# A change to a kernel

A Trainium2 kernel in raw Bass. Each change is traced through the code before it is run; then its result is given, and at the end why.

## The inputs

From the reference program:

~~~python
kernel_name = 'mk_perceiver_d2_seqx_r4_2c201e'
~~~

The reference program's inputs, by name, type and shape:

~~~text
x: float32 [1, 128, 256]
ctx_768: float32 [1, 12544, 192]
L0_xattn_Wq: float32 [256, 512]
L0_xattn_Wk: float32 [192, 512]
L0_xattn_Wv: float32 [192, 512]
L0_xattn_Wo: float32 [512, 256]
L0_xattn_bo: float32 [256]
L0_attn_Wq: float32 [256, 256]
L0_attn_Wk: float32 [256, 256]
L0_attn_Wv: float32 [256, 256]
L0_attn_Wo: float32 [256, 256]
L0_ffn_router_w: float32 [256, 16]
L0_ffn_router_b: float32 [16]
L0_ffn_w_gate: float32 [16, 256, 352]
L0_ffn_w_up: float32 [16, 256, 352]
L0_ffn_w_down: float32 [16, 352, 256]
L0_ffn_sw_gate: float32 [256, 352]
L0_ffn_sw_up: float32 [256, 352]
L0_ffn_sw_down: float32 [352, 256]
L1_xattn_Wq: float32 [256, 256]
L1_xattn_bq: float32 [256]
L1_xattn_Wk: float32 [192, 256]
L1_xattn_bk: float32 [256]
L1_xattn_Wv: float32 [192, 256]
L1_xattn_bv: float32 [256]
L1_xattn_Wo: float32 [256, 256]
L1_xattn_bo: float32 [256]
L1_attn_Wq: float32 [256, 256]
L1_attn_bq: float32 [256]
L1_attn_Wk: float32 [256, 256]
L1_attn_bk: float32 [256]
L1_attn_Wv: float32 [256, 256]
L1_attn_bv: float32 [256]
L1_attn_Wo: float32 [256, 256]
L1_attn_bo: float32 [256]
L1_attn_g1: float32 [256]
L1_attn_be1: float32 [256]
L1_attn_W1: float32 [256, 1024]
L1_attn_b1: float32 [1024]
L1_attn_W2: float32 [1024, 256]
L1_attn_b2: float32 [256]
L1_attn_g2: float32 [256]
L1_attn_be2: float32 [256]
L1_ffn_Wr: float32 [256, 8]
L1_ffn_W1: float32 [8, 256, 1024]
L1_ffn_b1: float32 [8, 1024]
L1_ffn_W2: float32 [8, 1024, 256]
L1_ffn_b2: float32 [8, 256]
~~~

## The kernel

This version passes the check below. Parts that the changes do not touch are left out, as marked.

~~~python
from contextlib import ExitStack
import numpy as np
import concourse.bass as bass
from concourse import mybir
F32 = mybir.dt.float32
F32R = mybir.dt.float32r
U32 = mybir.dt.uint32
BF16 = mybir.dt.bfloat16
ALU = mybir.AluOpType
ACT = mybir.ActivationFunctionType
AX = mybir.AxisListType.X
P = 128
D = 256
DK = 2
C = 192
CB = C - P
S = 12544
TILES = S // P
GT = 2
GROUPS = TILES // GT
GK = GT * P
RAW = 2 * GK
UNITS = 4
HEADS = (8, 16)
HD = (64, 16)
SLOTS = 2
# ... lines 27 to 37 left out
def xq_offsets(layer):
    inner = HEADS[layer] * HD[layer]
    nb = inner // P
    at, o = {}, 0
    for name, n in ((("wq", DK * inner), ("wk", nb * QS)) if layer == 0 else
                    (("wq", DK * 512), ("wka", D), ("wkb", D), ("bk", D), ("bv", D), ("bq", UNITS))) + (
                    ("wva", inner), ("wvb", inner), ("wo", nb * D), ("bo", D)):
        at[name] = o
        o += n
    return at, o
XQ0, XQ0W = xq_offsets(0)
XQ1, XQ1W = xq_offsets(1)
CONST = {"ident": 0, "before": 128, "causal": 256, "mask2": 384, "mask8": 386, "iota": 394, "rb": 410, "rw": 426,
         "mask4": 458, "pick": 462}
CONSTW = 464
LA = {"wq": 0, "wk": 512, "wv": 1024, "wo": 1536}
LB = {"wq": 0, "wk": 512, "wv": 1024, "wo": 1536, "wr": 2048, "bqk": 2064, "bv": 2576, "bo": 2832,
# ... lines 55 to 61 stand in the diff
        names = {}
        def sem(name):
            if name not in names:
                names[name] = stack.enter_context(nc.semaphore(name))
            return names[name]
        ps = stack.enter_context(nc.psum_tensor("ps", [P, 8, 512], F32))
        raw = [sb(f"raw{s}", [P, RAW]) for s in range(SLOTS)]
        t_ha = [sb(f"t_ha{s}", [P, GK], F32R) for s in range(SLOTS)]
        t_la = [sb(f"t_la{s}", [P, GK], F32R) for s in range(SLOTS)]
        t_b = [sb(f"t_b{s}", [P, GK], F32R) for s in range(SLOTS)]
        t_e = [sb(f"t_e{s}", [CB + 2, GK], F32R) for s in range(SLOTS)]
# ... lines 73 to 82 stand in the diff
        scr = wide[:, 2048:4096]
        half16 = scr.bitcast(BF16)
        ring = sb("ring", [P, 4 * W0])
        wa = sb("wa", [P, XQ0W])
        wx1 = sb("wx1", [P, XQ1W])
        cst = sb("cst", [P, CONSTW])
        wlb = sb("wlb", [P, LBW])
        wv_ha = sb("wv_ha", [P, 512], F32R)
        wv_la = sb("wv_la", [P, 512], F32R)
        wv_hb = sb("wv_hb", [P, 512], F32R)
        wv_lb = sb("wv_lb", [CB, 512], F32R)
        wk_ha = sb("wk_ha", [P, D], F32R)
        wk_la = sb("wk_la", [P, D], F32R)
        wk_hb = sb("wk_hb", [P, D], F32R)
        wk_he = sb("wk_he", [CB + 2, D], F32R)
        wk_le = sb("wk_le", [CB + 2, D], F32R)
        v_sb = [sb(f"v_sb{i}", [P, 512]) for i in range(2)]
        ones = sb("ones", [P, CB])
# ... lines 101 to 108 left out
        idx = sb("idx", [P, 8], U32)
        b2 = sb("b2", [E1, D])
        m_t = sb("m_t", [16, P])
# ... lines 112 to 118 stand in the diff
        BACK1 = (4, 1)
        def tile_buffer(layer, slot, j):
            return 2 * slot + j if layer == 0 else j
# ... lines 122 to 125 left out
        def unit_halves(tile, odd, rows=slice(0, CB)):
            return tile[rows, :].rearrange("p (b w k) -> p w b k", w=2, k=GK)[:, odd]
        def chain(eng, name):
            count = [0]
            def link(ins):
                count[0] += 1
                ins.then_inc(sem(name), 1)
                eng.wait_ge(sem(name), count[0])
            return link
# ... lines 135 to 140 stand in the diff
            with eng.Fori(1, GROUPS // 2) as i:
                body(2 * i, 0, False)
                body(2 * i + 1, 1, False)
            body(GROUPS - 1, 0, False)
        @block.sync
        def _(sp):
# ... lines 147 to 173 stand in the diff
        @block.gpsimd
        def _(pool):
            pool.dma_start(wlb[:, 0:2048], la_in).then_inc(sem("la_loaded"), 16)
            pool.dma_start(wx1[:], xq1_in).then_inc(sem("xq1_loaded"), 16)
            pool.dma_start(b2[:], b2_in).then_inc(sem("b2_loaded"), 16)
            def load0(e, slot):
# ... lines 180 to 196 stand in the diff
            pool.dma_start(wlb[:], lb_in).then_inc(sem("lb_loaded"), 16)
            with pool.Fori(0, 3) as i:
                for k in range(4):
# ... lines 200 to 203 left out
            pool.wait_ge(sem("down0"), E0 + 1)
            pool.dma_start(ring[:, 0:W1], ex1_in[0]).then_inc(sem("big0"), 16)
# ... lines 206 to 212 stand in the diff
            big = (ring[:, 0:W1], ring[:, W1:2 * W1], probs[:], wide[:])
            for e in range(4, E1):
                pool.wait_ge(sem("down1"), e - 3)
                pool.dma_start(big[e % 4], ex1_in[e]).then_inc(sem(f"big{e % 4}"), 16)
        @block.scalar
        def _(act):
# ... lines 219 to 221 left out
            def keep_half(layer, t, q, first):
                units, depth = UNITS1[layer], DEPTH1[layer]
                if not first:
                    act.wait_ge(sem(f"run{layer}"), t - depth + 1)
                for u in range(units):
                    act.wait_ge(sem(f"s1b_{layer}"), t * units + u + 1)
                    c = (q * units + u) * 512
                    act.copy(half16[:, c:c + 512], ps[:, back_bank(layer, q) + u, :]).then_inc(sem(f"half{layer}"), 1)
            def exps(layer, t, j, first):
                units = HEADS[layer] // 4
                if layer == 0:
# ... lines 233 to 239 stand in the diff
                    n = t * units + u
                    act.wait_ge(sem(f"s2_{layer}"), n + 1)
                    if not first:
                        act.wait_ge(sem(f"pv{layer}"), n + 1 - 2 * units)
                    act.activation(probs[:, j * 2048 + u * 512:j * 2048 + (u + 1) * 512], ps[:, s_bank[layer][u], :],
                                   ACT.Exp).then_inc(sem(f"exp{layer}"), 1)
            def keep_keys(g, slot, first):
# ... lines 247 to 254 stand in the diff
                        keep_keys(g + 1, 1 - slot, first and slot == 0)
# ... lines 256 to 263 stand in the diff
                    body(2 * i, 0, False)
                    body(2 * i + 1, 1, False)
                body(GROUPS - 1, 0, False, True)
            def pass2(layer):
                def body(g, slot, first):
                    for j in range(GT):
                        exps(layer, g * GT + j, j, first and slot == 0)
                groups(act, body)
# ... lines 272 to 280 left out
            act.activation(run, run, ACT.Exp).then_inc(sem("prob_a"), 1)
            act.wait_ge(sem("pt_psum"), 1)
            act.copy(scr[:, 1024:2048], ps[:, 4:6, :]).then_inc(sem("pt_hi"), 1)
# ... lines 284 to 286 left out
            def silu(e, par):
# ... lines 288 to 290 left out
                act.activation(probs[:, par * 1024:par * 1024 + 384], ps[:, par, 0:384], ACT.Silu)\
# ... lines 292 to 300 left out
            act.activation(raw[1][:, 0:512], raw[1][:, 0:512], ACT.Exp).then_inc(sem("elu_exp"), 1)
# ... lines 302 to 325 left out
        def _(pe):
# ... lines 327 to 331 left out
            def mm(o, l, r, k, n, **more):
                return pe.matmul(o, l, r, start=(k == 0), stop=(k == n - 1), **more)
            def fold():
                pe.wait_ge(sem("xq0_loaded"), 16)
                inner = HEADS[0] * HD[0]
# ... lines 337 to 342 left out
                for c in range(2):
                    for part, (o, m) in enumerate(((0, P), (P, P), (2 * P, CB + 1))):
                        for b in range(2 * c, 2 * c + 2):
                            last = mm(ps[0:m, 1 + 3 * c + part, (b % 2) * 256:(b % 2) * 256 + 256],
# ... lines 347 to 350 left out
            def queries1():
                pe.wait_ge(sem("xq1_loaded"), 16)
                for u in range(UNITS):
                    for k in range(DK):
                        c = XQ1["wq"] + k * 512 + u * P
                        last = mm(ps[:, 0, u * P:(u + 1) * P], wx1[:, c:c + P], xt[:, k * P:(k + 1) * P], k, DK)
                last.then_inc(sem("q_psum"), 1)
                pe.wait_ge(sem("q_diag"), 2)
            def keys1(g, slot, first):
# ... lines 360 to 384 stand in the diff
                turn_x(3 * layer, 3 * layer, xn)
                if layer == 0:
# ... lines 387 to 397 stand in the diff
                    for j in range(GT):
                        t = g * GT + j
                        q = tile_buffer(layer, slot, j)
                        ks = slice(j * P, (j + 1) * P)
                        fresh = first and t < depth
                        for n in (*range(units, 2 * units), *range(units)):
                            cs = slice(n * 512, (n + 1) * 512)
                            if n >= units:
                                u = n - units
                                o = ps[:, back_bank(layer, q) + u, :]
                                if not (first and t < BACK1[layer]):
                                    pe.wait_ge(sem(f"half{layer}"), (t - BACK1[layer]) * units + u + 1)
                            else:
                                o = ps[:, front_bank(layer, q) + n, :]
                                if n == 0 and not fresh:
# ... lines 413 to 427 stand in the diff
                    scores1(2 * i, 0, False)
                    scores1(2 * i + 1, 1, False)
                scores1(GROUPS - 1, 0, False, True)
                pe.wait_ge(sem("lanes"), layer + 1)
                for h in range(heads):
                    last = pe.transpose(ps[:, 4 + h // 4, (h % 4) * P:(h % 4 + 1) * P], run[:, h * P:(h + 1) * P], ident)
                last.then_inc(sem("lanes_t"), 1)
                pe.wait_ge(sem("max_q"), layer + 1)
                pe.transpose(ps[0:heads, 2, 0:P], sm[:, 0:heads], ident).then_inc(sem("max_psum"), 1)
# ... lines 437 to 451 stand in the diff
                        pe.wait_ge(sem(f"exp{layer}"), n + 1 - units2)
                    ks = slice(j * P, (j + 1) * P)
                    cs = slice(u * 512, (u + 1) * 512)
                    o = ps[:, s_bank[layer][u], :]
                    if layer == 0:
                        mm(o, t_ha[slot][:, ks], q_ha[:, cs], 0, 5)
                        mm(o, t_ha[slot][:, ks], q_la[:, cs], 1, 5)
                        mm(o, t_la[slot][:, ks], q_ha[:, cs], 2, 5)
                        mm(o, t_b[slot][:, ks], q_b[:, cs], 3, 5)
                        last = mm(o, t_e[slot][0:CB + 1, ks], q_le[:, cs], 4, 5)
# ... lines 462 to 468 stand in the diff
                    if u == 0:
                        pe.wait_ge(sem(f"v_sb{layer}"), t + 1)
                    for k in range(4):
                        h = 4 * u + k
                        e = probs[:, j * 2048 + h * P:j * 2048 + (h + 1) * P]
                        if layer == 0:
                            last = pe.matmul(ps[64 * (k % 2):64 * (k % 2) + 64, 4, (h // 2) * P:(h // 2 + 1) * P],
                                             v_sb[j][:, h * 64:(h + 1) * 64], e,
                                             start=(start and h < 2), stop=stop, skip_group_check=True)
                        else:
# ... lines 479 to 495 stand in the diff
                    for u in range(units2):
                        products(t, j, slot, u, first and slot == 0 and j == 0, last)
# ... lines 498 to 509 stand in the diff
                pair(1, 1, True)
# ... lines 511 to 517 stand in the diff
            for h in range(8):
                last = pe.matmul(ps[64 * (h % 2):64 * (h % 2) + 64, 5, (h // 2) * P:(h // 2 + 1) * P], ones[:],
                                 run[:, h * P:(h + 1) * P], start=(h < 2), stop=True, skip_group_check=True)
# ... lines 521 to 536 left out
            for c in range(4):
                last = mm(ps[:, 2 + c, :], qt[:, (c // 2) * P:(c // 2 + 1) * P], probs[:, c * 512:(c + 1) * 512], 0, 1)
            last.then_inc(sem("s_a"), 1)
            pe.wait_ge(sem("prob_a"), 1)
            for h in range(16):
                last = pe.transpose(ps[:, 2 + h // 4, (h % 4) * P:(h % 4 + 1) * P], run[:, h * P:(h + 1) * P], ident)
# ... lines 543 to 613 left out
            pe.wait_ge(sem("kv"), 1)
# ... lines 615 to 670 left out
        def _(dve):
            link = chain(dve, "dve_step")
            dve.wait_ge(sem("x_loaded"), 16)
            def norm(n, src, dst, eps, scale=None, shift=None):
# ... lines 675 to 679 left out
                last = dve.tensor_scalar(dst[:], src[:], stat[:, n, 6:7], stat[:, n, 10:11], ALU.subtract, ALU.mult)
                if scale is not None:
                    link(last)
                    link(dve.tensor_tensor(dst[:], dst[:], scale, ALU.mult))
# ... lines 684 to 689 left out
            def spread(ap, n):
                return ap.unsqueeze(2).to_broadcast([P, ap.shape[1], n])
            def fold():
                dve.wait_ge(sem("q_psum"), 1)
                link(dve.tensor_scalar(qt[:], ps[:, 0, :], float(HD[0]) ** -0.5, None, ALU.mult))
                for b in range(4):
                    last = dve.tensor_tensor(
                        scr[:, b * 2 * P:(b + 1) * 2 * P].rearrange("p (h q) -> p h q", h=2),
                        qt[:, b * P:(b + 1) * P].unsqueeze(1).to_broadcast([P, 2, P]),
                        spread(cst[:, CONST["mask2"]:CONST["mask2"] + 2], P), ALU.mult)
                last.then_inc(sem("q_diag"), 1)
                for c in range(2):
                    dve.wait_ge(sem("q_folded"), c + 1)
                    b = 1 + 3 * c
# ... lines 704 to 710 stand in the diff
            def queries1():
                dve.wait_ge(sem("q_psum"), 2)
                for u in range(UNITS):
                    link(dve.tensor_scalar(qt[:, u * P:(u + 1) * P], ps[:, 0, u * P:(u + 1) * P],
                                           wx1[:, XQ1["bq"] + u:XQ1["bq"] + u + 1], float(HD[1]) ** -0.5, ALU.add, ALU.mult))
                for u in range(UNITS):
                    last = dve.tensor_tensor(
                        scr[:, u * 512:(u + 1) * 512].rearrange("p (h q) -> p h q", h=4),
                        qt[:, u * P:(u + 1) * P].unsqueeze(1).to_broadcast([P, 4, P]),
                        spread(cst[:, CONST["mask4"]:CONST["mask4"] + 4], P), ALU.mult)
                link(last)
                link(dve.tensor_copy(q_ha[:], scr))
                for b, q in enumerate((q_la, q_b)):
# ... lines 724 to 727 left out
                dve.tensor_tensor(q_le[0:CB, :], scr[0:CB, :], q_ha[0:CB, :].bitcast(F32), ALU.subtract)\
                   .then_inc(sem("q_diag"), 1)
                dve.wait_ge(sem("q_diag"), 2)
            def value_parts(n, va, vb):
                link(dve.tensor_copy(wv_ha[:, 0:n], va))
                link(dve.tensor_copy(wv_hb[:, 0:n], vb))
                link(dve.tensor_tensor(wv_la[:, 0:n], va, wv_ha[:, 0:n].bitcast(F32), ALU.subtract))
                link(dve.tensor_tensor(wv_lb[:, 0:n], vb[0:CB, :], wv_hb[0:CB, 0:n].bitcast(F32), ALU.subtract))
            def key_parts():
                ka, kb = wx1[:, XQ1["wka"]:XQ1["wka"] + D], wx1[:, XQ1["wkb"]:XQ1["wkb"] + D]
                two = slice(CB, CB + 2)
# ... lines 739 to 750 left out
            def cross(layer):
                heads = HEADS[layer]
                units2 = heads // 4
# ... lines 754 to 760 left out
                link(dve.memset(run[:, 0:half], LOWEST))
                run16 = half16[:, 2048:2048 + half]
                link(dve.memset(run16, LOWEST))
                def maxima(g, slot, first):
                    for j in range(GT):
                        t = g * GT + j
# ... lines 767 to 769 left out
                        r = run[:, 0:half]
# ... lines 771 to 775 left out
                        if not (first and slot == 0 and j == 0):
                            dve.wait_ge(sem(f"run{layer}"), t)
                        dve.tensor_tensor(run16, half16[:, q * half:(q + 1) * half], run16, ALU.max)\
                           .then_inc(sem(f"run{layer}"), 1)
                groups(dve, maxima)
                dve.wait_ge(sem(f"front{layer}"), TILES)
                dve.wait_ge(sem(f"run{layer}"), TILES)
# ... lines 783 to 829 stand in the diff
                    if first:
                        dve.tensor_copy(run[:, 0:1024], e).then_inc(sem("lsum"), 1)
# ... lines 832 to 851 stand in the diff
                                      scr[CB:CB + 1, 0:1024], ALU.subtract).then_inc(sem("shift"), 1)
                else:
                    dve.tensor_scalar(q_le[CB:CB + 1, :], scr[CB:CB + 1, :], -1.0, None, ALU.mult).then_inc(sem("shift"), 1)
                    for s in range(SLOTS):
                        link(dve.memset(ke[s][CB:CB + 1, :].bitcast(F32), 1.0))
                    keep_keys(0, 0, True)
                body(0, 0, True)
                body(1, 1, True)
                with dve.Fori(1, GROUPS // 2) as i:
                    body(2 * i, 0, False)
                    body(2 * i + 1, 1, False)
                body(GROUPS - 1, 0, False, True)
# ... lines 864 to 869 stand in the diff
                link(dve.tensor_tensor(ya[:], ps[:, bank, 0:D], bias, ALU.add))
                dve.tensor_tensor(x[:], x[:], ya[:], ALU.add).then_inc(sem("x_done"), 1)
# ... lines 872 to 874 left out
            for s in range(SLOTS):
                link(dve.memset(t_e[s][CB:CB + 2, :].bitcast(F32), 1.0))
            dve.memset(ones[:], 1.0).then_inc(sem("ones"), 1)
# ... lines 878 to 880 left out
            link(dve.reciprocal(probs[:, 0:512], ps[:, 5, :]))
            dve.tensor_tensor(qt[:], ps[:, 4, :], probs[:, 0:512], ALU.mult).then_inc(sem("ot"), 1)
# ... lines 883 to 887 left out
            link(dve.tensor_scalar(qt[:, 0:D], ps[:, 0, 0:D], 0.25, None, ALU.mult))
            link(dve.tensor_copy(qt[:, D:2 * D], ps[:, 0, D:2 * D]))
            link(dve.tensor_copy(ya[:], ps[:, 1, 0:D]))
            for b in range(2):
                last = dve.tensor_tensor(probs[:, b * 1024:(b + 1) * 1024].rearrange("p (h q) -> p h q", h=8),
                                         qt[:, D + b * P:D + (b + 1) * P].unsqueeze(1).to_broadcast([P, 8, P]),
                                         spread(cst[:, CONST["mask8"]:CONST["mask8"] + 8], P), ALU.mult)
# ... lines 895 to 900 left out
            dve.tensor_tensor(run3, run3, spread(sm[:, 0:16], P), ALU.subtract).then_inc(sem("logit_a"), 1)
# ... lines 902 to 907 left out
            dve.tensor_tensor(yb[:].rearrange("p (h d) -> p h d", h=16), ps[:, 6, 0:D].rearrange("p (h d) -> p h d", h=16),
                              spread(sm[:, 32:48], 16), ALU.mult).then_inc(sem("head_out"), 1)
# ... lines 910 to 913 left out
            def softmax_small(n, width, bias):
# ... lines 915 to 921 left out
                dve.tensor_scalar(lg, lg, sm[:, 48:49], None, ALU.subtract).then_inc(sem("logit_r"), 1)
# ... lines 923 to 945 left out
            link(dve.scalar_tensor_tensor(sm[:, 176:192], ps[:, 6, 32:32 + E0], float(CAP), sm[:, 160:176],
                                          ALU.is_lt, ALU.mult))
            def hidden0(e, par):
# ... lines 949 to 951 left out
                dve.tensor_tensor(probs[:, 2048 + par * 1024:2048 + par * 1024 + 384], ps[:, 2 + par, 0:384],
                                  probs[:, par * 1024:par * 1024 + 384], ALU.mult).then_inc(sem("hid0"), 1)
            def sum0(e, par):
# ... lines 955 to 960 left out
                dve.scalar_tensor_tensor(ya[:], ps[:, 4 + par, 0:D], w, ya[:], ALU.mult, ALU.add)\
# ... lines 962 to 966 left out
            with dve.Fori(1, 4) as i:
                for k in range(1, 5):
                    hidden0(4 * i + k, k % 2)
                    sum0(4 * i + k - 1, (k - 1) % 2)
            sum0(E0, 0)
# ... lines 972 to 979 stand in the diff
            cross(1)
            dve.tensor_copy(qt[:], ps[:, 4, :]).then_inc(sem("o_sb"), 1)
            dve.wait_ge(sem("o_t"), 1)
            heads = ps[:, 5, :].rearrange("p (h w) -> p h w", w=32)
            link(dve.reciprocal(sm[:, 32:48], heads[:, :, 16:17].rearrange("p h o -> p (h o)")))
            link(dve.tensor_tensor(yb[:].rearrange("p (h d) -> p h d", h=16), heads[:, :, 0:16], spread(sm[:, 32:48], 16),
                                   ALU.mult))
            dve.tensor_tensor(yb[:], yb[:], wx1[:, XQ1["bv"]:XQ1["bv"] + D], ALU.add).then_inc(sem("head_out"), 1)
            head_t(1)
            add_y(2, 5, wx1[:, XQ1["bo"]:XQ1["bo"] + D])
# ... lines 990 to 997 left out
            dve.tensor_scalar(raw[1][:, 0:512], qt[:], 0.0, None, ALU.min).then_inc(sem("elu_in"), 1)
            dve.wait_ge(sem("elu_exp"), 1)
            link(dve.tensor_scalar(raw[0][:, 0:512], raw[1][:, 0:512], -1.0, None, ALU.add))
            link(dve.scalar_tensor_tensor(qt[:], qt[:], 0.0, raw[0][:, 0:512], ALU.max, ALU.add))
            link(dve.tensor_tensor(raw[0][:, 0:512], qt[:], qt[:], ALU.mult))
            dve.tensor_reduce(sm[:, 0:32], raw[0][:, 0:512].rearrange("p (h d) -> p h d", h=32), AX, ALU.add)\
# ... lines 1004 to 1007 left out
            dve.tensor_tensor(qt3, qt3, spread(sm[:, 64:96], 16), ALU.mult).then_inc(sem("unit_qk"), 1)
# ... lines 1009 to 1014 left out
            dve.tensor_copy(raw[0][:, D:2 * D], ps[:, 3, 0:D]).then_inc(sem("kv"), 1)
# ... lines 1016 to 1038 left out
            dve.scalar_tensor_tensor(sel[:, 3 * P:4 * P], sel[:, nxt * P:(nxt + 1) * P], 0.0, sel[:, 0:P],
                                     ALU.is_lt, ALU.mult).then_inc(sem("picked"), 1)
# ... lines 1041 to 1072 left out
    return (np.eye(P, dtype=f), (p[:, None] < p[None, :]).astype(f),
            np.where(p[None, :] > p[:, None], f(-1e30), f(0)).astype(f),
            (p[:, None] // 64 == np.arange(2)[None, :]).astype(f),
            (p[:, None] // 16 == np.arange(8)[None, :]).astype(f),
            np.broadcast_to(np.arange(E0, dtype=f)[None, :], (P, E0))), (
            (p[:, None] % 64 // 16 == np.arange(4)[None, :]).astype(f),
            (p[:, None] == CB + np.arange(2)[None, :]).astype(f))
def kernel(**inputs):
# ... lines 1081 to 1083 left out
    ctx = a["ctx_768"].reshape(GROUPS, P, GT, C)
# ... lines 1085 to 1087 left out
    first, last = constants()
# ... lines 1089 to 1098 left out
    arrays = {
        "x_in": a["x"][0],
        "ctx_in": pack,
        "xq0_in": xq0_pack(a["L0_xattn_Wq"], a["L0_xattn_Wk"], a["L0_xattn_Wv"], a["L0_xattn_Wo"], a["L0_xattn_bo"]),
        "xq1_in": xq1_pack(*(a["L1_xattn_" + n] for n in ("Wq", "Wk", "Wv", "Wo", "bo", "bq", "bk", "bv"))),
        "const_in": np.concatenate([*first, rows(a["L0_ffn_router_b"]), tiles(a["L0_ffn_router_w"]), *last], 1),
        "la_in": np.concatenate([tiles(a["L0_attn_" + n].T) for n in ("Wq", "Wk", "Wv", "Wo")], 1),
        "lb_in": np.concatenate([tiles(L1["Wq"]), tiles(L1["Wk"]), tiles(L1["Wv"]), tiles(L1["Wo"]), tiles(a["L1_ffn_Wr"]),
# ... lines 1107 to 1109 left out
        "ff_in": np.concatenate([tiles(L1["W1"]), tiles(L1["W2"])], 1),
        "ex0_in": ex0,
        "ex1_in": ex1,
        "b2_in": a["L1_ffn_b2"],
    }
    nc = bacc.Bacc("TRN2", target_bir_lowering=False, num_devices=1)
    given, aps = {}, []
    for name, v in arrays.items():
        v = np.ascontiguousarray(v)
# ... lines 1119 to 1124 stand in the diff
~~~

## The check

Each version is built for the chip and then run in the instruction-level simulator with its race detector on. The run must end, and the outputs must be finite and agree with the reference within bounds. A version can fail by a data race, a semaphore race, a deadlock, NaN or inf, wrong values, a read of memory that it has not written, or a refusal by the build. The simulator fills memory that was never written with NaN and refuses most reads of bytes that still belong to an earlier tile.

## Change 1, to the kernel above

~~~diff
--- before.py
+++ after.py
@@ -55,7 +55,7 @@
       "g1": 3088, "be1": 3344, "b2": 3600, "g2": 3856, "be2": 4112, "b1": 4368}
 LBW = 4376
 FFW = DK * 1024 + F1T * D
-def perceiver(nc, x_in, ctx_in, xq0_in, xq1_in, const_in, la_in, lb_in, ff_in, ex0_in, ex1_in, b2_in, out):
+def perceiver(nc, x_in, ctx_in, xq0_in, xq1_in, const_in, la_in, lb_in, ff_in, ex0_in, ex1_in, b2_in, kv, out):
     with ExitStack() as stack:
         def sb(name, shape, dt=F32):
             return stack.enter_context(nc.sbuf_tensor(name, shape, dt))
@@ -73,10 +73,10 @@
         q_ha = sb("q_ha", [P, 2048], F32R)
         q_la = sb("q_la", [P, 1024], F32R)
         q_b = sb("q_b", [P, 1024], F32R)
-        q_he = sb("q_he", [CB + 1, 1024], F32R)
+        q_he = sb("q_he", [P, 1024], F32R)
         q_le = sb("q_le", [CB + 1, 2048], F32R)
         kk = (q_la, q_b)
-        ke = (q_he, sb("ke", [CB + 1, 1024], F32R))
+        ke = (q_he, sb("ke", [P, 1024], F32R))
         probs = sb("probs", [P, W1])
         wide = sb("wide", [P, W1])
         run = wide[:, 0:2048]
@@ -112,7 +112,9 @@
         sel = sb("sel", [E1, 4 * P])
         ident = cst[:, 0:128]
         s_bank = ((0, 1), (0, 1, 3, 7))
-        v_bank = ((2, 3), (2, 2))
+        v_bank = (2, 3)
+        stage = probs[:, 0:2048]
+        kv_sb = run
         block = stack.enter_context(nc.Block())
         UNITS1 = (1, 2)
         DEPTH1 = (4, 2)
@@ -135,6 +137,8 @@
         def ctx_count(phase, slot, g):
             per_phase = (GROUPS + 1) // 2 if slot == 0 else GROUPS // 2
             return 16 * (phase * per_phase + 1) + 8 * (g - slot)
+        def kv_count(slot, g):
+            return 16 + 8 * (g - slot)
         def groups(eng, body):
             body(0, 0, True)
             body(1, 1, True)
@@ -147,27 +151,55 @@
             sp.dma_start(x[:], x_in).then_inc(sem("x_loaded"), 16)
             sp.dma_start(cst[:], const_in).then_inc(sem("const_loaded"), 16)
             sp.dma_start(wa[:], xq0_in).then_inc(sem("xq0_loaded"), 16)
-            for layer in range(2):
-                def load_hi(g, slot, first):
-                    if not first:
-                        sp.wait_ge(sem(f"hi{layer}"), g - 1)
-                    sp.dma_start(raw[slot][:], ctx_in[g]).then_inc(sem(f"ctx{slot}"), 16)
-                def load_all(g, slot, first):
-                    if not first:
-                        sp.wait_ge(sem(f"split{layer}"), g - 1)
-                    sp.dma_start(raw[slot][:], ctx_in[g]).then_inc(sem(f"ctx{slot}"), 16)
-                if layer == 1:
-                    sp.wait_ge(sem("split0"), GROUPS)
-                groups(sp, load_hi)
-                sp.wait_ge(sem(f"hi{layer}"), GROUPS)
-                load_all(0, 0, True)
-                load_all(1, 1, True)
+            def load(layer, g, slot, first):
+                if not first:
+                    sp.wait_ge(sem(f"hi{layer}"), g - 1)
+                sp.dma_start(raw[slot][:], ctx_in[g]).then_inc(sem(f"ctx{slot}"), 16)
+            def load_all(g, slot, first):
+                if not first:
+                    sp.wait_ge(sem("split0"), g - 1)
+                sp.dma_start(raw[slot][:], ctx_in[g]).then_inc(sem(f"ctx{slot}"), 16)
+            def store_kv(g, slot):
+                sp.wait_ge(sem("staged"), 2 * g + 2)
+                sp.dma_start(kv[g], stage[:, slot * 1024:(slot + 1) * 1024]).then_inc(sem(f"kv_out{slot}"), 16)
+            def load_kv(g, slot, first):
+                if not first:
+                    sp.wait_ge(sem("v_sb1"), (g - 1) * GT)
+                sp.dma_start(kv_sb[:, slot * 1024:(slot + 1) * 1024], kv[g]).then_inc(sem(f"kv_in{slot}"), 16)
+            def max_row(layer):
                 sp.wait_ge(sem("max_t"), layer + 1)
                 sp.dma_start(scr[CB:CB + 1, 0:HEADS[layer] * P], m_t[0:HEADS[layer], :]).then_inc(sem("max_row"), 16)
-                with sp.Fori(1, GROUPS // 2) as i:
-                    load_all(2 * i, 0, False)
-                    load_all(2 * i + 1, 1, False)
-                load_all(GROUPS - 1, 0, False)
+            groups(sp, lambda g, slot, first: load(0, g, slot, first))
+            sp.wait_ge(sem("hi0"), GROUPS)
+            load_all(0, 0, True)
+            load_all(1, 1, True)
+            max_row(0)
+            with sp.Fori(1, GROUPS // 2) as i:
+                load_all(2 * i, 0, False)
+                load_all(2 * i + 1, 1, False)
+            load_all(GROUPS - 1, 0, False)
+            sp.wait_ge(sem("split0"), GROUPS)
+            load(1, 0, 0, True)
+            load(1, 1, 1, True)
+            with sp.Fori(1, GROUPS // 2) as i:
+                load(1, 2 * i, 0, False)
+                store_kv(2 * i - 2, 0)
+                load(1, 2 * i + 1, 1, False)
+                store_kv(2 * i - 1, 1)
+            load(1, GROUPS - 1, 0, False)
+            store_kv(GROUPS - 3, 0)
+            store_kv(GROUPS - 2, 1)
+            store_kv(GROUPS - 1, 0)
+            sp.wait_ge(sem("kv_out0"), kv_count(0, GROUPS - 1))
+            sp.wait_ge(sem("kv_out1"), kv_count(1, GROUPS - 2))
+            sp.wait_ge(sem("lanes_t"), 2)
+            load_kv(0, 0, True)
+            load_kv(1, 1, True)
+            max_row(1)
+            with sp.Fori(1, GROUPS // 2) as i:
+                load_kv(2 * i, 0, False)
+                load_kv(2 * i + 1, 1, False)
+            load_kv(GROUPS - 1, 0, False)
             sp.wait_ge(sem("result"), 1)
             sp.dma_start(out, x[:]).then_inc(sem("stored"), 16)
             sp.wait_ge(sem("stored"), 16)
@@ -180,17 +212,30 @@
                 pool.dma_start(ring[:, slot * W0:(slot + 1) * W0], ex0_in[e]).then_inc(sem(f"ring{slot}"), 16)
             for e in range(4):
                 load0(e, e)
-            def round_hi(layer):
-                def body(g, slot, first):
-                    pool.wait_ge(sem(f"ctx{slot}"), ctx_count(2 * layer, slot, g))
-                    if not first:
-                        pool.wait_ge(sem("s1_0" if layer == 0 else "k1"), (g - 1) * (GT if layer == 0 else 1))
-                    b = raw[slot][0:CB, GK:2 * GK]
-                    pool.tensor_tensor(t_e[slot][0:CB, :], b, ones[0:CB, 0:1].to_broadcast([CB, GK]), ALU.mult)
-                    pool.tensor_copy(t_ha[slot][:], raw[slot][:, 0:GK]).then_inc(sem(f"hi{layer}"), 1)
-                groups(pool, body)
+            one = ones[:, 0:1].to_broadcast([P, GK])
+            def round_hi(g, slot, first):
+                pool.wait_ge(sem(f"ctx{slot}"), ctx_count(0, slot, g))
+                if not first:
+                    pool.wait_ge(sem("s1_0"), (g - 1) * GT)
+                pool.tensor_tensor(t_e[slot][0:CB, :], raw[slot][0:CB, GK:2 * GK], one[0:CB], ALU.mult)
+                pool.tensor_tensor(t_ha[slot][:], raw[slot][:, 0:GK], one, ALU.mult).then_inc(sem("hi0"), 1)
+            def split_all(g, slot, first):
+                pool.wait_ge(sem(f"ctx{slot}"), ctx_count(2, slot, g))
+                if not first:
+                    pool.wait_ge(sem("v1"), g - 1)
+                r = raw[slot]
+                pool.tensor_tensor(t_e[slot][0:CB, :], r[0:CB, GK:2 * GK], one[0:CB], ALU.mult)
+                pool.tensor_tensor(t_ha[slot][:], r[:, 0:GK], one, ALU.mult)
+                pool.tensor_tensor(t_b[slot][:], r[:, GK:2 * GK], one, ALU.mult).then_inc(sem("part1"), 1)
+                pool.wait_ge(sem("part1"), 2 * g + 1)
+                pool.tensor_tensor(t_la[slot][:], r[:, 0:GK], t_ha[slot][:].bitcast(F32), ALU.subtract)\
+                    .then_inc(sem("part1"), 1)
+                pool.wait_ge(sem("part1"), 2 * g + 2)
+                pool.tensor_tensor(t_b[slot][CB:P, :], r[CB:P, GK:2 * GK], t_b[slot][CB:P, :].bitcast(F32),
+                                   ALU.subtract).then_inc(sem("hi1"), 1)
+                pool.wait_ge(sem("hi1"), g + 1)
             pool.wait_ge(sem("ones"), 1)
-            round_hi(0)
+            groups(pool, round_hi)
             pool.wait_ge(sem("x_done"), 1)
             pool.dma_start(wa[:, 0:FFW], ff_in).then_inc(sem("ff_loaded"), 16)
             pool.wait_ge(sem("x_done"), 2)
@@ -206,7 +251,7 @@
             pool.dma_start(ring[:, W1:2 * W1], ex1_in[1]).then_inc(sem("big1"), 16)
             pool.wait_ge(sem("split0"), GROUPS)
             pool.wait_ge(sem("pv0"), 2 * TILES)
-            round_hi(1)
+            groups(pool, split_all)
             pool.wait_ge(sem("x_done"), 4)
             pool.dma_start(probs[:], ex1_in[2]).then_inc(sem("big2"), 16)
             pool.dma_start(wide[:], ex1_in[3]).then_inc(sem("big3"), 16)
@@ -233,7 +278,7 @@
                     act.wait_ge(sem("v_psum0"), t + 1)
                     if not first:
                         act.wait_ge(sem("pv0"), (t - 1) * units)
-                    act.copy(v_sb[j][:], ps[:, v_bank[0][j], :]).then_inc(sem("v_sb0"), 1)
+                    act.copy(v_sb[j][:], ps[:, v_bank[j], :]).then_inc(sem("v_sb0"), 1)
                     if not first:
                         act.wait_ge(sem("lsum"), t - 1)
                 for u in range(units):
@@ -247,8 +292,13 @@
                 act.wait_ge(sem("k1"), g + 1)
                 if not first:
                     act.wait_ge(sem("s1_1"), (g - 1) * GT)
-                act.copy(t_la[slot][:], ps[:, 6, 0:GK])
-                act.copy(t_b[slot][:], ps[:, 6, GK:2 * GK]).then_inc(sem("keys1"), 1)
+                act.copy(ke[slot][:, 0:512], ps[:, 6, :]).then_inc(sem("keys1"), 1)
+                if not first:
+                    act.wait_ge(sem(f"kv_out{slot}"), kv_count(slot, g - 2))
+                act.copy(stage[:, slot * 1024 + 512:(slot + 1) * 1024], ps[:, 6, :]).then_inc(sem("staged"), 1)
+            def keep_values(g, slot):
+                act.wait_ge(sem("v1"), g + 1)
+                act.copy(stage[:, slot * 1024:slot * 1024 + 512], ps[:, 7, :]).then_inc(sem("staged"), 1)
             def pass1(layer):
                 def body(g, slot, first, last=False):
                     if layer == 1 and not last:
@@ -256,8 +306,11 @@
                     for j in range(GT):
                         q = tile_buffer(layer, slot, j)
                         keep_half(layer, g * GT + j, q, first and (slot == 0 or layer == 0))
+                        if layer == 1 and j == 0 and not last:
+                            keep_values(g + 1, 1 - slot)
                 if layer == 1:
                     keep_keys(0, 0, True)
+                    keep_values(0, 0)
                 body(0, 0, True)
                 body(1, 1, True)
                 with act.Fori(1, GROUPS // 2) as i:
@@ -360,25 +413,28 @@
                 pe.wait_ge(sem("hi1"), g + 1)
                 if not first:
                     pe.wait_ge(sem("keys1"), g)
+                    pe.wait_ge(sem("staged"), 2 * g - 1)
                 for b in range(2):
                     o = ps[:, 6, b * GK:(b + 1) * GK]
-                    ws = slice(b * P, (b + 1) * P)
-                    mm(o, wk_ha[:, ws], t_ha[slot][:], 0, 2)
-                    last = mm(o, wk_he[:, ws], t_e[slot][:], 1, 2)
-                last.then_inc(sem("k1"), 1)
-            def keys2(g, slot, first):
-                if not first:
-                    pe.wait_ge(sem("kk"), g)
-                pe.wait_ge(sem("split1"), g + 1)
-                for b in range(2):
-                    o = ps[:, 5, b * GK:(b + 1) * GK]
                     ws = slice(b * P, (b + 1) * P)
                     mm(o, wk_ha[:, ws], t_ha[slot][:], 0, 5)
                     mm(o, wk_la[:, ws], t_ha[slot][:], 1, 5)
                     mm(o, wk_ha[:, ws], t_la[slot][:], 2, 5)
                     mm(o, wk_hb[:, ws], t_b[slot][:], 3, 5)
                     last = mm(o, wk_le[:, ws], t_e[slot][:], 4, 5)
-                last.then_inc(sem("k2"), 1)
+                last.then_inc(sem("k1"), 1)
+            def values1(g, slot, first):
+                if not first:
+                    pe.wait_ge(sem("staged"), 2 * g)
+                for j in range(GT):
+                    ks = slice(j * P, (j + 1) * P)
+                    o = ps[:, 7, j * D:(j + 1) * D]
+                    mm(o, t_ha[slot][:, ks], wv_ha[:, 0:D], 0, 5)
+                    mm(o, t_ha[slot][:, ks], wv_la[:, 0:D], 1, 5)
+                    mm(o, t_la[slot][:, ks], wv_ha[:, 0:D], 2, 5)
+                    mm(o, t_b[slot][:, ks], wv_hb[:, 0:D], 3, 5)
+                    last = mm(o, t_b[slot][0:CB, ks], wv_lb[:, 0:D], 4, 5)
+                last.then_inc(sem("v1"), 1)
             def cross(layer):
                 heads = HEADS[layer]
                 units2 = heads // 4
@@ -387,11 +443,11 @@
                     fold()
                 else:
                     queries1()
-                def scores1(g, slot, first, last=False):
+                def scores1(g, slot, first, after=False):
                     if layer == 0:
                         pe.wait_ge(sem("hi0"), g + 1)
                     else:
-                        if not last:
+                        if not after:
                             keys1(g + 1, 1 - slot, False)
                         pe.wait_ge(sem("keys1"), g + 1)
                     units, depth = UNITS1[layer], DEPTH1[layer]
@@ -413,15 +469,19 @@
                                     pe.wait_ge(sem(f"front{layer}"), t - depth + 1)
                             if layer == 0:
                                 mm(o, t_ha[slot][:, ks], q_ha[:, cs], 0, 2)
-                                last = mm(o, t_e[slot][0:CB + 1, ks], q_he[:, cs], 1, 2)
+                                last = mm(o, t_e[slot][0:CB + 1, ks], q_he[0:CB + 1, cs], 1, 2)
                             else:
-                                keys, queries = ((t_la[slot], q_la), (t_b[slot], q_b))[n // 2]
-                                last = mm(o, keys[:, ks], queries[:, (n % 2) * 512:(n % 2 + 1) * 512], 0, 1)
+                                b, w = divmod(n, 2)
+                                last = mm(o, ke[slot][:, b * GK + j * P:b * GK + (j + 1) * P],
+                                          (q_la, q_b)[b][:, w * 512:(w + 1) * 512], 0, 1)
                             if n >= units:
                                 last.then_inc(sem(f"s1b_{layer}"), 1)
                         last.then_inc(sem(f"s1_{layer}"), 1)
+                        if layer == 1 and j == 0 and not after:
+                            values1(g + 1, 1 - slot, False)
                 if layer == 1:
                     keys1(0, 0, True)
+                    values1(0, 0, True)
                 scores1(0, 0, True)
                 scores1(1, 1, True)
                 with pe.Fori(1, GROUPS // 2) as i:
@@ -437,15 +497,14 @@
                 pe.wait_ge(sem("shift"), layer + 1)
                 def values(t, j, slot, skip):
                     if not skip:
-                        pe.wait_ge(sem(f"v_sb{layer}"), t - 1 + layer)
+                        pe.wait_ge(sem("v_sb0"), t - 1)
                     ks = slice(j * P, (j + 1) * P)
-                    n = heads * HD[layer]
-                    o = ps[:, v_bank[layer][j], 0:n]
-                    mm(o, t_ha[slot][:, ks], wv_ha[:, 0:n], 0, 5)
-                    mm(o, t_ha[slot][:, ks], wv_la[:, 0:n], 1, 5)
-                    mm(o, t_la[slot][:, ks], wv_ha[:, 0:n], 2, 5)
-                    mm(o, t_b[slot][:, ks], wv_hb[:, 0:n], 3, 5)
-                    mm(o, t_b[slot][0:CB, ks], wv_lb[:, 0:n], 4, 5).then_inc(sem(f"v_psum{layer}"), 1)
+                    o = ps[:, v_bank[j], :]
+                    mm(o, t_ha[slot][:, ks], wv_ha[:], 0, 5)
+                    mm(o, t_ha[slot][:, ks], wv_la[:], 1, 5)
+                    mm(o, t_la[slot][:, ks], wv_ha[:], 2, 5)
+                    mm(o, t_b[slot][:, ks], wv_hb[:], 3, 5)
+                    mm(o, t_b[slot][0:CB, ks], wv_lb[:], 4, 5).then_inc(sem("v_psum0"), 1)
                 def scores2(t, j, slot, u, skip):
                     n = t * units2 + u
                     if not skip:
@@ -462,7 +521,7 @@
                     else:
                         us = slice(u * GK + j * P, u * GK + (j + 1) * P)
                         mm(o, kk[slot][:, us], q_ha[:, cs], 0, 2)
-                        last = mm(o, ke[slot][:, us], q_le[:, cs], 1, 2)
+                        last = mm(o, ke[slot][0:CB + 1, us], q_le[:, cs], 1, 2)
                     last.then_inc(sem(f"s2_{layer}"), 1)
                 def products(t, j, slot, u, start, stop):
                     pe.wait_ge(sem(f"exp{layer}"), t * units2 + u + 1)
@@ -479,17 +538,13 @@
                             last = pe.matmul(ps[32 * k:32 * k + 32, 4, u * P:(u + 1) * P], v_sb[j][:, h * 32:(h + 1) * 32],
                                              e, start=(start and u == 0), stop=stop, skip_group_check=True)
                     last.then_inc(sem(f"pv{layer}"), 1)
-                def step(g, slot, j, first=False, last=False, keys=True):
+                def step(g, slot, j, first=False, last=False):
                     t = g * GT + j
                     ns, nj = (slot, 1) if j == 0 else (1 - slot, 0)
                     if j == 1 and not last:
-                        pe.wait_ge(sem(f"split{layer}"), g + 2)
-                    if not last:
-                        values(t + 1, nj, ns, layer == 0 and first and slot == 0 and j == 0)
-                    if layer == 1 and j == 0 and keys:
-                        keys2(g + 1, 1 - slot, False)
-                    if layer == 1 and j == 1 and not last:
-                        pe.wait_ge(sem("kk"), g + 2)
+                        pe.wait_ge(sem("split0" if layer == 0 else "kk"), g + 2)
+                    if layer == 0 and not last:
+                        values(t + 1, nj, ns, first and slot == 0 and j == 0)
                     for u in range(units2):
                         if not last:
                             scores2(t + 1, nj, ns, u, False)
@@ -498,12 +553,9 @@
                 def pair(g, slot, first):
                     step(g, slot, 0, first)
                     step(g, slot, 1, first)
-                pe.wait_ge(sem(f"split{layer}"), 1)
-                if layer == 1:
-                    keys2(0, 0, True)
-                values(0, 0, 0, True)
-                if layer == 1:
-                    pe.wait_ge(sem("kk"), 1)
+                pe.wait_ge(sem("split0" if layer == 0 else "kk"), 1)
+                if layer == 0:
+                    values(0, 0, 0, True)
                 for u in range(units2):
                     scores2(0, 0, 0, u, True)
                 pair(0, 0, True)
@@ -511,7 +563,7 @@
                 with pe.Fori(1, GROUPS // 2) as i:
                     pair(2 * i, 0, False)
                     pair(2 * i + 1, 1, False)
-                step(GROUPS - 1, 0, 0, keys=False)
+                step(GROUPS - 1, 0, 0)
                 step(GROUPS - 1, 0, 1, last=True)
             cross(0)
             pe.wait_ge(sem("lsum"), TILES)
@@ -704,7 +756,7 @@
                     cs = slice(c * 512, (c + 1) * 512)
                     dve.tensor_copy(q_ha[:, cs], ps[:, b, :])
                     dve.tensor_copy(q_b[:, cs], ps[:, b + 1, :])
-                    link(dve.tensor_copy(q_he[:, cs], ps[0:CB + 1, b + 2, :]))
+                    link(dve.tensor_copy(q_he[0:CB + 1, cs], ps[0:CB + 1, b + 2, :]))
                     dve.tensor_tensor(q_la[:, cs], ps[:, b, :], q_ha[:, cs].bitcast(F32), ALU.subtract)
                     dve.tensor_tensor(q_le[0:CB, cs], ps[0:CB, b + 2, :], q_he[0:CB, cs].bitcast(F32), ALU.subtract)\
                        .then_inc(sem("q_chunk"), 1)
@@ -783,47 +835,46 @@
                 dve.tensor_copy(run[:, half:2 * half], run16).then_inc(sem("lanes"), 1)
                 if layer == 0:
                     value_parts(512, wa[:, XQ0["wva"]:XQ0["wva"] + 512], wa[:, XQ0["wvb"]:XQ0["wvb"] + 512])
-                else:
-                    value_parts(D, wx1[:, XQ1["wva"]:XQ1["wva"] + D], wx1[:, XQ1["wvb"]:XQ1["wvb"] + D])
                 dve.wait_ge(sem("lanes_t"), layer + 1)
                 dve.tensor_reduce(sm[:, 0:heads], ps[:, 4:4 + heads // 4, :].rearrange("p b (h n) -> p (b h) n", n=P), AX,
                                   ALU.max).then_inc(sem("max_q"), 1)
                 dve.wait_ge(sem("max_psum"), layer + 1)
                 dve.tensor_copy(m_t[0:heads, :], ps[0:heads, 2, 0:P]).then_inc(sem("max_t"), 1)
                 def split(g, slot, first):
-                    dve.wait_ge(sem(f"ctx{slot}"), ctx_count(2 * layer + 1, slot, g))
+                    dve.wait_ge(sem(f"ctx{slot}"), ctx_count(1, slot, g))
                     if not first:
-                        dve.wait_ge(sem(f"v_psum{layer}"), (g - 1) * GT)
-                        if layer == 0:
-                            dve.wait_ge(sem("s2_0"), (g - 1) * GT * units2)
-                        else:
-                            dve.wait_ge(sem("k2"), g - 1)
+                        dve.wait_ge(sem("v_psum0"), (g - 1) * GT)
+                        dve.wait_ge(sem("s2_0"), (g - 1) * GT * units2)
                     r = raw[slot]
                     dve.tensor_copy(t_ha[slot][:], r[:, 0:GK])
                     dve.tensor_copy(t_e[slot][0:CB, :], r[0:CB, GK:2 * GK])
-                    dve.tensor_copy(t_b[slot][:], r[:, GK:2 * GK]).then_inc(sem(f"part{layer}"), 1)
-                    dve.wait_ge(sem(f"part{layer}"), g + 1)
+                    dve.tensor_copy(t_b[slot][:], r[:, GK:2 * GK]).then_inc(sem("part0"), 1)
+                    dve.wait_ge(sem("part0"), g + 1)
                     dve.tensor_tensor(t_la[slot][:], r[:, 0:GK], t_ha[slot][:].bitcast(F32), ALU.subtract)
                     dve.tensor_tensor(t_b[slot][CB:P, :], r[CB:P, GK:2 * GK], t_b[slot][CB:P, :].bitcast(F32),
-                                      ALU.subtract).then_inc(sem(f"split{layer}"), 1)
-                def keep_values(t, j, first):
-                    dve.wait_ge(sem("v_psum1"), t + 1)
+                                      ALU.subtract).then_inc(sem("split0"), 1)
+                def keep_values(t, slot, j, first):
                     if not first:
                         dve.wait_ge(sem("pv1"), (t - 1) * units2)
+                    v = kv_sb[:, slot * 1024 + j * D:slot * 1024 + (j + 1) * D]
                     dve.tensor_copy(v_sb[j][:].rearrange("p (h w) -> p h w", w=32)[:, :, 0:16],
-                                    ps[:, v_bank[1][j], 0:D].rearrange("p (h d) -> p h d", h=16)).then_inc(sem("v_sb1"), 1)
+                                    v.rearrange("p (h d) -> p h d", h=16)).then_inc(sem("v_sb1"), 1)
                 def keep_keys(g, slot, first):
-                    dve.wait_ge(sem("k2"), g + 1)
+                    dve.wait_ge(sem(f"kv_in{slot}"), kv_count(slot, g))
                     if not first:
                         dve.wait_ge(sem("s2_1"), (g - 1) * GT * units2)
-                    keys = [ps[w * CB:(w + 1) * CB, 5, :].rearrange("p (b k) -> p b k", b=2) for w in range(2)]
-                    dve.tensor_copy(unit_halves(kk[slot], 0), keys[0])
-                    dve.tensor_copy(unit_halves(kk[slot], 1), keys[1]).then_inc(sem("kk_hi"), 1)
+                    at = (slice(0, CB), slice(CB, P))
+                    keys = [kv_sb[at[w], slot * 1024 + 512:(slot + 1) * 1024].rearrange("p (b k) -> p b k", b=2)
+                            for w in range(2)]
+                    dve.tensor_copy(unit_halves(kk[slot], 0, at[0]), keys[0])
+                    dve.tensor_copy(unit_halves(kk[slot], 1, at[1]), keys[1]).then_inc(sem("kk_hi"), 1)
                     dve.wait_ge(sem("kk_hi"), g + 1)
                     for w in range(2):
-                        dve.tensor_tensor(unit_halves(kk[slot], w, slice(CB, P)), keys[w],
-                                          unit_halves(kk[slot], w).bitcast(F32), ALU.subtract)
-                    dve.tensor_copy(ke[slot][0:CB, :], kk[slot][0:CB, :].bitcast(F32)).then_inc(sem("kk"), 1)
+                        dve.tensor_tensor(unit_halves(kk[slot], w, at[1 - w]), keys[w],
+                                          unit_halves(kk[slot], w, at[w]).bitcast(F32), ALU.subtract)
+                    dve.tensor_copy(unit_halves(ke[slot], 0), unit_halves(kk[slot], 0, at[0]).bitcast(F32))
+                    dve.tensor_copy(unit_halves(ke[slot], 1), unit_halves(kk[slot], 1, at[1]).bitcast(F32))\
+                       .then_inc(sem("kk"), 1)
                 def sum_lanes(t, j, first):
                     dve.wait_ge(sem("exp0"), (t + 1) * units2)
                     e = probs[:, j * 2048:j * 2048 + 1024]
@@ -832,20 +883,21 @@
                     else:
                         dve.wait_ge(sem("lsum"), t)
                         dve.tensor_tensor(run[:, 0:1024], run[:, 0:1024], e, ALU.add).then_inc(sem("lsum"), 1)
-                def tile(t, j, first):
+                def tile(t, slot, j, first):
                     if layer == 0:
                         sum_lanes(t, j, first and j == 0)
                     else:
-                        keep_values(t, j, first)
+                        keep_values(t, slot, j, first)
                 def body(g, slot, first, last=False):
                     start = first and slot == 0
-                    tile(g * GT, 0, start)
-                    if not last:
+                    tile(g * GT, slot, 0, start)
+                    if not last and layer == 0:
                         split(g + 1, 1 - slot, start)
-                    tile(g * GT + 1, 1, start)
+                    tile(g * GT + 1, slot, 1, start)
                     if not last and layer == 1:
                         keep_keys(g + 1, 1 - slot, start)
-                split(0, 0, True)
+                if layer == 0:
+                    split(0, 0, True)
                 dve.wait_ge(sem("max_row"), 16 * (layer + 1))
                 if layer == 0:
                     dve.tensor_tensor(q_le[CB:CB + 1, 0:1024], q_he[CB:CB + 1, :].bitcast(F32),
@@ -864,6 +916,8 @@
                 if layer == 0:
                     dve.wait_ge(sem("xq1_loaded"), 16)
                     key_parts()
+                    dve.wait_ge(sem("v_psum0"), TILES)
+                    value_parts(D, wx1[:, XQ1["wva"]:XQ1["wva"] + D], wx1[:, XQ1["wvb"]:XQ1["wvb"] + D])
                 dve.wait_ge(sem(f"pv{layer}"), TILES * units2)
             def add_y(n, bank, bias):
                 dve.wait_ge(sem("y"), n + 1)
@@ -972,8 +1026,6 @@
             dve.wait_ge(sem("acc0"), E0 + 1)
             dve.tensor_tensor(x[:], x[:], ya[:], ALU.add).then_inc(sem("x_done"), 1)
             dve.wait_ge(sem("x_done"), 3)
-            for s in range(SLOTS):
-                link(dve.memset(ke[s][CB:CB + 1, :].bitcast(F32), 0.0))
             for i in range(2):
                 link(dve.memset(v_sb[i][:], 0.0))
                 link(dve.memset(v_sb[i][:].rearrange("p (h w) -> p h w", w=32)[:, :, 16:17], 1.0))
@@ -1119,6 +1171,7 @@
         given[name] = v
         aps.append(nc.dram_tensor(name, v.shape, mybir.dt.from_np(v.dtype), kind="ExternalInput").ap())
     out = nc.dram_tensor("out", (P, D), F32, kind="ExternalOutput").ap()
-    perceiver(nc, *aps, out)
+    kv = nc.dram_tensor("kv", (GROUPS, P, 4 * GK), F32).ap()
+    perceiver(nc, *aps, kv, out)
     r = run_bass_kernel_spmd(nc, [given], core_ids=[0])
     return r.results[0]["out"].reshape(1, P, D)
~~~

### Trace

1. Hunks in order.
 - Signature: gains `kv`, a DRAM scratch tensor.
 - `q_he` and `ke[1]` grow from CB+1 to 128 partitions.
 - `v_bank` becomes `(2, 3)`; `stage` aliases `probs[:, 0:2048]`, `kv_sb` aliases `run` (`wide[:, 0:2048]`).
 - `kv_count` is added.
 - SP: layer 1 loads the context once, stores `stage` to `kv`, reloads it into `kv_sb`; `kv_out*`, `kv_in*`, `staged`.
 - Pool: `round_hi` serves layer 0; `split_all` makes all five parts in layer 1; `part1`, `hi1`.
 - ACT: `keep_keys` writes `ke` and `stage`; `keep_values` copies bank 7.
 - PE: `keys1` takes five terms, `values1` writes bank 7, `keys2` goes; pass 2 of layer 1 makes no values.
 - DVE: split is layer 0 only; values and keys come from `kv_sb`; layer 1 `value_parts` moves to the end of `cross(0)`; the zero memset of `ke` goes.
 - Host: `kv` of (49, 128, 1024) F32.

2. Context counts. S = 12544 gives 98 tiles and 49 groups. Slot 0 carries 25 loads per phase, slot 1 carries 24. Layer 0 takes phases 0 and 1, layer 1 phase 2. `ctx_count(2, 0, 0)` = 16·51 = 816, which is the 51st slot-0 load. `load(1, g)` waits `hi1 >= g-1`, so `split_all(g-2)` has read `raw`. The first two follow `split0 >= GROUPS`. This agrees.

3. `split_all` on Pool. Does the in-place subtract read stale data? The `t_b` product increments `part1` to 2g+1, which is waited before `t_la` reads `t_ha`; `t_la` makes it 2g+2, waited before the last subtract. The Trainium skill's GPSIMD page warns that consecutive Pool instructions do not hold the cores together; every dependent read has a semaphore wait here, and each core handles its own partitions anyway. All operands are SBUF and `one` is `ones[:, 0:1]` broadcast, written before `wait_ge(sem("ones"), 1)`. Reuse: `v1 >= g-1` means `values1(g-2)`, which follows `keys1(g-2)` on PE, so all readers of that slot are done. Layer 1 scores read `ke`, not `t_*`. DVE no longer increments `part1`; it uses `part0`.

4. `staged` arithmetic. ACT order is keys(0), values(0), keys(1), tile 0, values(1), tile 1, and so on. Keys(g) gives 2g+1, values(g) gives 2g+2. `keys1(g)` waits 2g-1, so both bank 6 reads of g-1 are over. `values1(g)` waits 2g, so the bank 7 read of g-1 is over. For g=1 these are 1 and 2; for g=48, 95 and 96. No PE write meets an ACT read in those banks.

5. Accumulation in banks 6 and 7. Two 256-column groups run one after the other in each. The second start clears bits of a finished group, and no further matmul adds to that one, so its data survives.

6. Can bank 7 clash with score banks? `front_bank` and `back_bank` are left out. Depth 2 of two units for the front and `BACK1[1]` = 1 of two units for the back need six banks, with keys at 6; the printed lines show no other user of 7 in this pass. Afterwards the lane transposes write banks 4 to 7. PE waits `lanes`, which follows `run1 >= TILES`, which follows tile 97's `half1` copy on ACT, later in its FIFO than `keep_values(48)`. That orders the reads.

7. Deadlock in pass 1. PE in `scores1(g)`: `keys1(g+1)` needs `hi1 >= g+2` and `staged >= 2g+1`. The latter is ACT's `keep_keys(g)`, which needs `kv_out` for g-2. That store needs `staged >= 2g-2` and comes after `load(1, g)` on SP, needing `hi1 >= g-1`. Pool's `split_all(g+1)` needs `v1 >= g`, i.e. `values1(g-1)`, already issued in `scores1(g-2)`. ACT's `keep_values(g+1)` sits after tile 2g, and PE issues `values1(g+1)` after tile 2g. Everything points backwards. At g=48 `after` and `last` skip both sides alike.

8. Stores. i runs 1 to 23: stores 0..45, then 46 slot 0, 47 slot 1, 48 slot 0. `kv_out0` ends at 400 = `kv_count(0, 48)`, `kv_out1` at 384 = `kv_count(1, 47)`. One store per slot is in flight, because `keep_keys(g)` waits `kv_count(slot, g-2)` before either half of `stage` is rewritten.

9. DRAM read after write, and `probs` reuse. SP waits both final counts before `load_kv(0)`; the DMA page says the full count means landed. ACT's pass 2 `exps` overwrites `probs[:, 0:2048]`, but only after `s2_1`, after `kk`, after `kv_in0`, after those waits. Closed on both memories.

10. `kv_sb` over `run`. Might DMA overwrite maxima? SP waits `lanes_t >= 2`, the last transposes of `run`; DVE's remaining work in this layer uses `sm`, `m_t`, `scr`, `q_le`. `sum_lanes` is layer 0 only. The later `wide` load waits `x_done >= 4`.

11. Reuse of `kv_sb`. `load_kv(g)` waits `v_sb1 >= 2(g-1)`, i.e. values of g-2 copied. `keep_keys(g-2)` also reads that slot; it runs in `body(g-3)`, before those copies on strict-FIFO DVE. `keep_values` in `body(g)` relies on the `kv_in` wait inside `keep_keys(g)`, issued one body earlier; `keep_keys(0)` precedes `body(0)`. Both hold.

12. Key layout. Bank 6 holds unit 2b+w in rows 64w.., columns 256b... For w=1 the high part now lies in rows 64:128 and the low in 0:64, the opposite of before. Is the query symmetric? `mask4` tests `p % 64 // 16`, and `wq` is 512 wide for four 128-column units over 256 inner, so the rows appear twice; `q_ha` multiplies either half alike. `ke` rows 0:64 take the high part for both w, matching `q_le` rows 0:64. The subtract's two SBUF inputs both start at `at[w]`, so the quadrant rule is kept. `kk_hi >= g+1` guards its read.

13. Row CB of `ke`. The pass 1 copy now writes it with keys, and the zero memset is gone. Before pass 2, `memset(ke[s][CB:CB+1, :], 1.0)` restores all 1024 columns, after pass 1 readers are counted through `front1`; `keep_keys` writes only rows 0:CB. Pass 1 reads columns 0:512, written over all 128 rows.

14. Is `wv_*` rewritten too early or read too soon? `v_psum0 >= TILES` covers layer 0 readers. `values1(0)` follows `queries1`, which waits `q_diag >= 2` from DVE, later in its order than `value_parts`. `xq1_loaded` is waited first.

15. Pass 2. PE waits `kk >= g+2` at j=1; DVE reaches `keep_keys(g+1)` after `keep_values(2g+1)`, needing `pv1 >= 8g`, already issued. `s2_1 >= 8g` covers tiles to 2g-1. The last group skips both. `products` keep their `v_sb1` wait. No cycle.

16. Space. Only partition counts grow; free bytes per partition are unchanged.

17. Weighing. No fault was found. The riskiest new access is `load_kv` writing over `run` from DRAM just stored; `sp.wait_ge(sem("lanes_t"), 2)` and the two `kv_out` waits close it. The unseen bank functions remain a small doubt. The forecast is a pass.

Verdict before the run: it passes the check (chance of passing: 84 in 100).

### Result

The version passed the check.

## Why change 1 passed

A near version failed with a data race:

~~~text
RaceCondition: Serialization hazard (Pool instruction with Q7 core 4 reading SBUF partitions 64-79 then Pool instruction with Q7 core 0 reading SBUF partitions 64-79): the earlier instruction is Pool instruction #131 and engine Pool is only synchronized with Pool instructions through #130 when the current instruction issues; two Q7 cores both reading, or both writing, the same 16 SBUF partitions at the same time can corrupt data and hang the Pool engine (seen on trn2 hardware). Make the Pool engine wait for the earlier instruction's completion before it issues the current one.
Earlier instruction:
[cut]
~~~

From that version to this one (the hunks that bear on the fault; 4 others are left out):

~~~diff
--- before.py
+++ after.py
@@ -230,8 +228,11 @@
                 pool.tensor_tensor(t_ha[slot][:], r[:, 0:GK], one, ALU.mult)
                 pool.tensor_tensor(t_b[slot][:], r[:, GK:2 * GK], one, ALU.mult).then_inc(sem("part1"), 1)
-                pool.wait_ge(sem("part1"), g + 1)
-                pool.tensor_tensor(t_la[slot][:], r[:, 0:GK], t_ha[slot][:].bitcast(F32), ALU.subtract)
+                pool.wait_ge(sem("part1"), 2 * g + 1)
+                pool.tensor_tensor(t_la[slot][:], r[:, 0:GK], t_ha[slot][:].bitcast(F32), ALU.subtract)\
+                    .then_inc(sem("part1"), 1)
+                pool.wait_ge(sem("part1"), 2 * g + 2)
                 pool.tensor_tensor(t_b[slot][CB:P, :], r[CB:P, GK:2 * GK], t_b[slot][CB:P, :].bitcast(F32),
                                    ALU.subtract).then_inc(sem("hi1"), 1)
+                pool.wait_ge(sem("hi1"), g + 1)
             pool.wait_ge(sem("ones"), 1)
             groups(pool, round_hi)
~~~

The easiest place to break was the last Pool subtract in `split_all`, whose operands are `[CB:P]` and so start at partition 64. Counted from that start, as is settled for Pool, its core 0 serves partitions 64-79. In the full-height `t_la` subtract just before it, core 4 serves those partitions.

The rule comes from the message: two Q7 cores must not both read, or both write, the same 16 partitions at one time, and Pool must wait for the earlier completion.

The near version waited `part1` at `g + 1`, which only the `t_b` product raised. Its `t_la` subtract had no increment, so nothing held back the last subtract. The message's core 4 then core 0 on 64-79 fits that pair; it names no lines, so #131 is likely the `t_la` subtract and #130 the `t_b` product.

Here `t_la` increments `part1` to 2g+2, and `pool.wait_ge(sem("part1"), 2 * g + 2)` stands before the last subtract. The added `pool.wait_ge(sem("hi1"), g + 1)` guards the reverse order: the next group's full-height `t_ha` product puts core 4 back on 64-79. The near run stopped at the first pair, so a version lacking only the `hi1` wait is not run. The simulator's pass settles nothing about the chip.

The trace in hindsight. The trace reached the pass without seeing the main risk. Step 3 quoted the deciding `part1` wait, but for stale data only, and did not mention `hi1 >= g+1`.

Step 3 is false in "each core handles its own partitions anyway": the subtract starting at 64 gives partitions 64-79 to core 0, while the full-height one gives them to core 4.

Step 10 is false in "DVE's remaining work in this layer uses `sm`, `m_t`, `scr`, `q_le`": it also reads `kv_sb` and writes `v_sb`, `kk` and `ke`. Those reads are ordered by `kv_in`, so its conclusion stands.

Step 6 rested on the left-out bank functions, and step 12 on the left-out packing of `wq`. The pass settles both for the simulator. The counts 816, 400, 384, 95 and 96 recount correctly.

To carry over. When Pool takes over work in slices, compare the start partitions of its instructions, also where others stand between them: where they differ and the partitions overlap, check for a wait that covers the earlier one's completion, in both directions round the loop.
